# A change to a kernel

A Trainium2 kernel in raw Bass. Each change is traced through the code before it is run; then its result is given, and at the end why.

## The inputs

From the reference program:

~~~python
kernel_name = 'mk_gnn_resnorm_d2_gnn_r8_e5390e'
_drawn_inputs = setup_inputs
def setup_inputs(seed: int=0):
    np.random.seed(seed)
    _w = jnp.asarray
    def _rec_inputs():
        import jax
        import jax.numpy as jnp
        _gk = jax.random.key(seed)
        x = -0.000202 + 1 * jax.random.normal(jax.random.fold_in(_gk, 1), (6250, 128), jnp.float32)
        _s = jax.random.randint(jax.random.fold_in(_gk, 2), (100000,), 0, 6250, jnp.int32)
        _d = jax.random.randint(jax.random.fold_in(_gk, 3), (100000,), 0, 6250, jnp.int32)
        _loop = jnp.arange(6250, dtype=jnp.int32)
        src = jnp.concatenate([_s, _d, _loop])
        dst = jnp.concatenate([_d, _s, _loop])
        _o = jnp.argsort(dst, stable=True)
        src = src[_o]
        dst = dst[_o]
        edge_weight = jax.random.uniform(jax.random.fold_in(_gk, 13), (206250,), jnp.float32, 0.0, 1)
        return (x, src, dst, edge_weight)
    x, src, dst, edge_weight = _rec_inputs()
    def _L0_gnn_setup():
        import jax, jax.numpy as jnp
        import numpy as np
        N_NODES = 6250
        N_EDGES = 200000
        IN_CH = 128
        HEAD = 8
        OUT_CH = 16
        LEAKY_ALPHA = 0.3
        key = jax.random.key(seed)
        k1, k2, k3, k4, k5, k6 = jax.random.split(key, 6)
        x = jax.random.normal(k1, (N_NODES, IN_CH), dtype=jnp.float32)
        w1 = jax.random.normal(k2, (IN_CH, HEAD * OUT_CH), dtype=jnp.float32) * (1.0 / np.sqrt(IN_CH))
        w2 = jax.random.normal(k3, (IN_CH, HEAD * OUT_CH), dtype=jnp.float32) * (1.0 / np.sqrt(IN_CH))
        a = jax.random.normal(k4, (1, HEAD * OUT_CH), dtype=jnp.float32) * 0.1
        src = jax.random.randint(k5, (N_EDGES,), 0, N_NODES, dtype=jnp.int32)
        tgt = jax.random.randint(k6, (N_EDGES,), 0, N_NODES, dtype=jnp.int32)
        return {'x': x, 'w1': w1, 'w2': w2, 'a': a, 'src': src, 'tgt': tgt}
    _L0_gnn_all = _L0_gnn_setup()
    _L0_gnn_in = {k: v for k, v in _L0_gnn_all.items() if k in ('w1', 'w2', 'a')}
    del _L0_gnn_all
    def _L1_gnn_setup():
        import jax, jax.numpy as jnp
        import numpy as np
        N_NODES = 1250
        N_EDGES = 80000
        FEAT_DIM = 128
        AGG_STRENGTH = 0.3
        EPS = 1e-08
        key = jax.random.key(seed)
        k1, k2, k3, k4 = jax.random.split(key, 4)
        features = jax.random.normal(k1, (N_NODES, FEAT_DIM), dtype=jnp.float32)
        edge_weights = jax.random.uniform(k2, (N_EDGES,), dtype=jnp.float32)
        src = jax.random.randint(k3, (N_EDGES,), 0, N_NODES, dtype=jnp.int32)
        tgt = jax.random.randint(k4, (N_EDGES,), 0, N_NODES, dtype=jnp.int32)
        edges = jnp.stack([src, tgt], axis=1)
        return {'features': features, 'edge_weights': edge_weights, 'edges': edges}
    _L1_gnn_all = _L1_gnn_setup()
    _L1_gnn_in = {k: v for k, v in _L1_gnn_all.items() if k in ()}
    del _L1_gnn_all
    return {'x': x, 'src': src, 'dst': dst, 'edge_weight': edge_weight, 'L0_gnn_w1': _L0_gnn_in['w1'], 'L0_gnn_w2': _L0_gnn_in['w2'], 'L0_gnn_a': _L0_gnn_in['a']}
def setup_inputs(seed=0):
    import zlib
    import numpy as np
    out = dict(_drawn_inputs(seed))
    spreads = {}
    factors = {}
    for name, (base, spread) in spreads.items():
        noise = np.random.default_rng([zlib.crc32(name.encode()), seed]).standard_normal(out[name].shape)
        drawn = base * np.exp(spread * noise) if base else spread * noise
        out[name] = jnp.asarray(drawn.astype(out[name].dtype))
    for name, factor in factors.items():
        out[name] = (out[name] * factor).astype(out[name].dtype)
    return out
~~~

## The kernel

This version passes the check below. Parts that the changes do not touch are left out, as marked.

~~~python
import concourse.bass as bass
from concourse import mybir
from contextlib import ExitStack
def graph_kernel(nc, x, src, dst, edge_weight, w1, w2, a, out):
    fp32, bf16, i32, i16 = mybir.dt.float32, mybir.dt.bfloat16, mybir.dt.int32, mybir.dt.int16
    ALU, ACT, AX = mybir.AluOpType, mybir.ActivationFunctionType, mybir.AxisListType
    ds = bass.ds
    P = 128
    N, C = x.shape
    E = src.shape[0]
    HEADS, CH = 8, 16
    SLOPE, MIX = 0.3, 0.3
    EPS_COUNT, EPS_NORM = 1e-8, 1e-5
    ET, NT = -(-E // P), -(-N // P)
    K = 16
    NG = -(-(ET + NT - 1) // K)
    NS = NG * K
    SM = NS // P
    NA = NT + 1
    B, J = 4, K // 4
    RING = 4
    QW = NS // 4
    FULL_E, TAIL_E = E // P, E % P
    FULL_N, TAIL_N = N // P, N % P
    WX = C + HEADS
    W1 = C + 1
    SLOTS = K + 1
    BIG = 1e30
    NO_NODE = 1000000
    CT = 7
    CHUNKS = NT // CT
    ACT_TILES = 4
    XB = 4
    BLOCKS = -(-NT // XB)
    assert NS % P == 0 and NT % CT == 0 and K * HEADS == P and TAIL_E and TAIL_N
    assert NG % RING == 0 and BLOCKS * XB <= RING * K
    def dram(name, shape, dt):
        return nc.dram_tensor(name, shape, dt, kind="Internal").ap()
# ... lines 39 to 45 left out
    with ctx:
        def sb(name, shape, dt=fp32):
            return ctx.enter_context(nc.sbuf_tensor(name, shape, dt))
        def ps(name, shape=(P, 512), dt=fp32):
            return ctx.enter_context(nc.psum_tensor(name, list(shape), dt))
        def sem(name):
            return ctx.enter_context(nc.semaphore(name))
        def sems(names):
            return [sem(n) for n in names.split()]
        neg_iota = sb("neg_iota", [P, P])
        tile_no = sb("tile_no", [P, SM])
        step_no = sb("step_no", [P, SM])
        ident = sb("ident", [P, P])
# ... lines 59 to 77 left out
        S = sb("S", [P, RING * K, P])
# ... lines 79 to 83 left out
        rescale = sb("rescale", [P, 2, HEADS])
        ST = sb("ST", [P, 2, B * P])
        weighted = sb("weighted", [P, B * P])
        scan_a = sb("scan_a", [P, P])
        scan_b = sb("scan_b", [P, P])
        last_max = sb("last_max", [1, HEADS, SLOTS])
        first_max = sb("first_max", [1, HEADS, SLOTS])
        up = sb("up", [1, HEADS, SLOTS])
        down = sb("down", [1, HEADS, SLOTS])
        updown = sb("updown", [1, 2, P])
        shift = sb("shift", [1, 2, HEADS])
        below = sb("below", [P, P])
        stats = sb("stats", [P, CT, 6])
        mv = sb("mv", [P, 2, CT, 2])
        rstd = sb("rstd", [P, 2, 3, CT])
        small = sb("small", [P, 4, SM])
        w12 = logits[:, :, :, :].rearrange("p r h k -> p (r h k)")[:, 0:2 * WX].rearrange("p (a w) -> p a w", a=2)
        a_rep = scan_a
        tab_f = weighted[:, :].rearrange("p (a q e) -> p a q e", a=2, q=2)
# ... lines 103 to 107 left out
        TR = 8
# ... lines 109 to 117 left out
        psA = ps("psA")
        psB = ps("psB")
# ... lines 120 to 128 left out
        tab_ready, tab_ps, tab_out, local_out = sems("tab_ready tab_ps tab_out local_out")
        locals_out, prev_in, starts_out, next_in, through_out = sems(
            "locals_out prev_in starts_out next_in through_out")
        starts_made, through_made, node_tiles_ready = sems("starts_made through_made node_tiles_ready")
        idx_ready, neg_ready = sems("idx_ready neg_ready")
        rows_in = [[sem(f"rows_in{p}{j}") for j in range(J)] for p in range(RING)]
        flags_in = [sem("flags_in0"), sem("flags_in1")]
        square_done, S_ready, ST_ps, ST_sb, U_ready, relu_done, reduced, logits_ready = sems(
            "square_done S_ready ST_ps ST_sb U_ready relu_done reduced logits_ready")
        logitsT, scan1, scan2, rows_ps, rows_sb, scan_up, updown_sb, updown_ps, scan3, scan4, maxT = sems(
            "logitsT scan1 scan2 rows_ps rows_sb scan_up updown_sb updown_ps scan3 scan4 maxT")
        shift1, shift2, below_ready, weights_ready, rescale_ps, rescale_log, rescale_sb, rescaled = sems(
            "shift1 shift2 below_ready weights_ready rescale_ps rescale_log rescale_sb rescaled")
        msg_ready, sums_ps, added = sems("msg_ready sums_ps added")
        idx1_ready, local1_ready, S1_ready, sums1_ps, added1 = sems(
            "idx1_ready local1_ready S1_ready sums1_ps added1")
        rows1_in = [[sem(f"rows1_in{p}{j}") for j in range(J)] for p in range(RING)]
        fin_merged, fin_v, fin_stats, fin_var, fin_std, fin_rs, fin_act, fin_dve = (
            [sem(f"{n}{rnd}") for rnd in range(2)] for n in
            "fin_merged fin_v fin_stats fin_var fin_std fin_rs fin_act fin_dve".split())
# ... lines 149 to 151 left out
        def number(G):
            return G[0] * RING + G[1]
        def half(G):
            return G[0] * (RING // 2) + G[1] // 2
        def lap(G):
            return G[0] + G[1] // RING
        def slot(G):
            return G[1] % RING * K
        def parity(G):
            return G[1] % 2
        def near(G, n):
            return G[0], G[1] + n
        def early(G, n):
            return isinstance(G[0], int) and number(G) < n
        def groups(engine, one):
            for g in range(RING):
                one((0, g))
            with engine.Fori(0, NG // RING - 1) as it:
                base = engine.snap(it + 1)
                for step in range(RING):
                    one((base, step))
        def last_group(n=0):
            return 0, NG - 1 + n
        def block_tiles(m):
            return range(m * XB, min(m * XB + XB, NT))
        def merge(engine, c, width, done):
            at = acc[:, c * CT:(c + 1) * CT, :, 0:width]
            engine.tensor_tensor(at[:, :, 0, :], at[:, :, 0, :], at[:, :, 1, :], ALU.add).then_inc(done, 1)
        @block.sync
        def _(sp):
# ... lines 182 to 291 left out
                def gather(G):
                    pool.wait_ge(ready, number(G) + 1)
                    for j in range(J):
                        if not early(G, RING):
                            pool.wait_ge(used, number(G) * (2 * J) + 2 * (j + 1 - RING * J))
                            pool.sem_inc(passed_by["pool"], 1)
                        for k in range(j * B, j * B + B):
                            pool.indirect_dma_start(rows[:, slot(G) + k, 0:width], None, table,
                                                    bass.IndirectOffsetOnAxis(ap=idx_g[:, slot(G) // K, k:k + 1], axis=0)) \
                                .then_inc(arrived[slot(G) // K][j], 16)
# ... lines 302 to 306 left out
        def _(pe):
# ... lines 308 to 310 left out
            def turn(m):
                if m >= 2:
                    pe.wait_ge(xT_sb, m - 1)
                for i, t in enumerate(block_tiles(m)):
                    tr = pe.transpose((psA, psB)[m % 2][:, i * P:i * P + P], x_sb[:, t, :], ident[:, :])
                tr.then_inc(xT_ps, 1)
            turn(0)
            for m in range(max(BLOCKS, SM)):
# ... lines 319 to 326 left out
                if m < BLOCKS:
                    pe.wait_ge(xT_sb, m + 1)
                    pe.wait_ge(w_ready, 2)
                    for i, t in enumerate(block_tiles(m)):
                        if t >= 2:
                            pe.wait_ge(h_sb[t % 2], 2 * (t // 2))
                        pe.matmul(psP[t % 2][:, 0:2 * WX], ST[:, m % 2, i * P:i * P + P],
                                  w12[:, :, :].rearrange("p a w -> p (a w)"), start=True, stop=True).then_inc(h_ps, 1)
                if m == SM - 1:
                    pe.wait_ge(tiles_row, 4)
# ... lines 337 to 340 left out
            for m in range(SM):
# ... lines 342 to 348 left out
                pe.transpose(bank[:, P:2 * P], local_s[:, m, :], ident[:, :])
                pe.transpose(bank[:, 2 * P:3 * P], tables[:, m % TR, 2, :].bitcast(fp32), ident[:, :]).then_inc(tab_ps, 1)
            def turn_S(G, j):
                b = number(G) * J + j
                pe.wait_ge(S_ready, b + 1)
                if not (early(G, 1) and j == 0):
                    pe.wait_ge(ST_sb, b)
                for k in range(B):
                    tr = pe.transpose(psT[:, k * P:k * P + P], S[:, slot(G) + j * B + k, :], ident[:, :])
                tr.then_inc(ST_ps, 1)
            tile_of = [0] * K
            def node_tiles(G):
                _, values = nc.values_load_multi_w_load_instructions(
                    node_tile_row[0:1, ds(number(G) * K, K)], [mybir.EngineType.PE], min_val=0, max_val=NA - 1,
                    skip_runtime_bounds_check_because="a step's node tile is at most NT")
                tile_of[:] = values
            def spread(G, j):
# ... lines 366 to 372 left out
                U = psU[j % 2]
# ... lines 374 to 384 left out
            def turn_logits(Q):
                q = number(Q)
                pe.wait_ge(logits_ready, q + 1)
                if not early(Q, 1):
                    pe.wait_ge(scan4, q)
                if not early(Q, 2):
                    pe.wait_ge(below_ready, q - 1)
                    pe.sem_inc(passed_by["pe"], 1)
                pe.transpose(psA[:, 0:P], logits[:, slot(Q) // K, :, :].rearrange("p h k -> p (h k)"), ident[:, :]).then_inc(logitsT, 1)
            def turn_ends(Q):
                q = number(Q)
                pe.wait_ge(scan2, q + 1)
                if not early(Q, 2):
                    pe.wait_ge(rescale_log, q - 1)
                pe.transpose(psB[0:1, 0:P], scan_b[:, P - 1:P], ident[:, :])
                pe.transpose(psB[0:1, P:2 * P], scan_b[:, 0:1], ident[:, :]).then_inc(rows_ps, 1)
            def turn_updown(Q):
                pe.wait_ge(updown_sb, number(Q) * 2 + 2)
                pe.sem_inc(passed_by["pe"], 1)
                pe.transpose(psB[:, 256:257], updown[0:1, 0, :], ident[0:1, 0:1])
                pe.transpose(psB[:, 257:258], updown[0:1, 1, :], ident[0:1, 0:1]).then_inc(updown_ps, 1)
            def turn_max(Q):
                pe.wait_ge(scan4, number(Q) + 1)
                if not early(Q, 1):
                    pe.wait_ge(below_ready, number(Q))
                    pe.sem_inc(passed_by["pe"], 1)
                pe.transpose(psA[:, P:2 * P], scan_b[:, :], ident[:, :]).then_inc(maxT, 1)
            def spread_shift(Q, more):
                if more:
                    pe.wait_ge(rows_sb, number(Q) * 3 + 6)
                    pe.sem_inc(passed_by["pe"], 1)
                pe.wait_ge(shift2, number(Q) + 1)
                pe.matmul(psB[:, 264:264 + HEADS], S[0:1, slot(Q), :], shift[0:1, 1, :], start=True, stop=True) \
                    .then_inc(rescale_ps, 1)
            def sums(Q, j):
                pe.wait_ge(msg_ready, number(Q) * J + (j + 1))
                for i in range(2):
                    n = (number(Q) * J + j) * 2 + i
                    if not (early(Q, 1) and j == 0):
                        pe.wait_ge(added, n * 2 - 2)
                    for e in range(2):
                        k = j * B + i * 2 + e
                        mm = pe.matmul(psP[i][:, e * 256:e * 256 + WX], S[:, slot(Q) + k, :], rows[:, slot(Q) + k, :],
                                       start=True, stop=True)
                    mm.then_inc(sums_ps, 1)
            def weave(G, spreads=True, chain=True, middle=True, summing=True):
                H, Q, O, L = (near(G, n) for n in (1, -1, -2, -3))
                for j in range(J):
                    if spreads:
                        if j == 0:
                            node_tiles(G)
                        turn_S(G if j + 1 < J else H, (j + 1) % J)
                        spread(G, j)
                    if j + 1 < J and summing:
                        sums(L, j + 1)
                    if j + 1 == J and middle:
                        sums(O, 0)
                    if j == 0 and chain:
                        turn_logits(Q)
                    if j == 0 and middle:
                        turn_max(O)
                    if j == 1 and chain:
                        turn_ends(Q)
                    if j == 2 and middle:
                        spread_shift(O, chain)
                    if j == 2 and chain:
                        turn_updown(Q)
# ... lines 452 to 473 left out
        def _(act):
            for m in range(BLOCKS):
                ts = block_tiles(m)
                act.wait_ge(xT_ps, m + 1)
                if m >= 2:
                    act.wait_ge(h_ps, block_tiles(m - 2)[-1] + 1)
                act.activation(ST[:, m % 2, 0:len(ts) * P], (psA, psB)[m % 2][:, 0:len(ts) * P], ACT.Copy).then_inc(xT_sb, 1)
                for i, t in enumerate(ts):
                    if t % 2 == 0:
                        act.wait_ge(h_ps, t + 1)
                        act.activation(rows[:, m * XB + i, :], psP[0][:, 0:WX], ACT.Copy).then_inc(h_sb[0], 1)
                        act.activation(hj[:, t, :], psP[0][:, WX:2 * WX], ACT.Copy).then_inc(h_sb[0], 1)
            def onehot(G, j):
                g = number(G)
                act.wait_ge(neg_ready, g + 1)
                if not early(G, RING):
                    act.wait_ge(sums_ps, g * (2 * J) + (2 * (j + 1) - 2 * RING * J))
                s0 = slot(G) + j * B
                for k in range(B):
                    op = act.activation(S[:, s0 + k, :], neg_iota[:, :], ACT.Square, scale=-1.0,
                                        bias=neg_local_g[:, parity(G), j * B + k:j * B + k + 1])
                op.then_inc(square_done, 1)
                act.wait_ge(square_done, g * J + (j + 1))
                act.activation(S[:, s0:s0 + B, :], S[:, s0:s0 + B, :], ACT.Relu, scale=-1.0, bias=one_col[:, :]).then_inc(S_ready, 1)
            def copy_ST(G, j):
                b = number(G) * J + j
                act.wait_ge(ST_ps, b + 1)
                if not (early(G, 1) and j < 2):
                    act.wait_ge(U_ready, b - 1)
                act.activation(ST[:, j % 2, :], psT[:, :], ACT.Copy).then_inc(ST_sb, 1)
            def exps(Q):
                q = number(Q)
                act.wait_ge(below_ready, q + 1)
                act.activation(rows[:, slot(Q):slot(Q) + K, C:WX].rearrange("p k h -> p h k"),
                               below[:, :].rearrange("p (h k) -> p h k", k=K), ACT.Exp).then_inc(weights_ready, 1)
            def exp_shift(Q):
                act.wait_ge(rescale_log, number(Q) + 1)
                act.activation(rescale[:, parity(Q), :], rescale[:, parity(Q), :], ACT.Exp).then_inc(rescale_sb, 1)
            def weave(G):
                H, O = near(G, 1), near(G, -2)
                copy_ST(G, 1)
                onehot(H, 0)
                copy_ST(G, 2)
                if not early(G, 2):
                    exps(O)
                onehot(H, 1)
                copy_ST(G, 3)
                onehot(H, 2)
                copy_ST(H, 0)
                if not early(G, 2):
                    exp_shift(O)
                onehot(H, 3)
            act.wait_ge(through_made, 2)
            act.wait_ge(starts_out, 32)
            for j in range(J):
                onehot((0, 0), j)
                if j == 0:
                    copy_ST((0, 0), 0)
            groups(act, weave)
            for n in (-1, 0):
                exps(last_group(n))
                exp_shift(last_group(n))
            for rnd in range(2):
                for c in range(CHUNKS + 1):
                    if c < CHUNKS:
                        act.wait_ge(fin_var[rnd], c + 1)
                        act.activation(rstd[:, c % 2, 0, :], mv[:, c % 2, :, 1], ACT.Sqrt, bias=eps_col[:, :]).then_inc(fin_std[rnd], 1)
                    if c >= 1:
                        act.wait_ge(fin_rs[rnd], c)
                        for i in range(ACT_TILES):
                            xt = x_sb[:, (c - 1) * CT + i, :]
# ... lines 545 to 547 left out
        def _(dve):
            dve.memset(x_sb[:, FULL_N:NT, :], 0.0).then_inc(fills, 1)
            dve.memset(eps_col[:, :], EPS_NORM).then_inc(fills, 1)
            dve.memset(one_col[:, :], 1.0).then_inc(fills, 1)
            dve.memset(small[:, 3, :], -BIG).then_inc(fills, 1)
            dve.memset(up[:, :, :], -BIG).then_inc(fills, 1)
            dve.memset(first_max[:, :, :], -BIG).then_inc(fills, 1)
            dve.wait_ge(last_in, 32)
            dve.wait_ge(consts, 7)
            dve.tensor_scalar(last_tile[:, :], last_dst[:, :], P.bit_length() - 1, None, ALU.logical_shift_right).then_inc(pre, 1)
            dve.wait_ge(pre, 1)
            dve.tensor_tensor(ends_at[:, :], last_tile[:, :], tile_no[:, :], ALU.add).then_inc(pre, 1)
            dve.wait_ge(pre, 2)
            def compare(c):
                if c >= 2:
                    dve.wait_ge(passed_used, c - 1)
                dve.tensor_scalar(passed[:, c % 2, :], iota, ends_at[:, c:c + 1], None, ALU.is_gt).then_inc(passed_ready, 1)
# ... lines 565 to 571 left out
            for i in range(2):
                dve.tensor_reduce(w12[:, i, C:WX], weighted[:, i * C:i * C + C].rearrange("p (h c) -> p h c", h=HEADS),
                                  AX.X, ALU.add).then_inc(pre, 1)
            dve.wait_ge(pre, 7)
            for i in range(2):
                dve.tensor_scalar(w12[:, i, C:WX], w12[:, i, C:WX], SLOPE, None, ALU.mult).then_inc(w_ready, 1)
            for m in range(max(BLOCKS, SM)):
                if m + 2 < SM:
# ... lines 580 to 584 left out
                if m < BLOCKS:
                    for i, t in enumerate(block_tiles(m)):
                        if t % 2:
                            dve.wait_ge(h_ps, t + 1)
                            dve.tensor_copy(rows[:, m * XB + i, :], psP[1][:, 0:WX]).then_inc(h_sb[1], 1)
                            dve.tensor_copy(hj[:, t, :], psP[1][:, WX:2 * WX]).then_inc(h_sb[1], 1)
            dve.wait_ge(tiles_row, 4)
            dve.tensor_tensor(node_tile_row[:, 0:NS], iota[0:1, :], edge_tile_row, ALU.subtract).then_inc(pre, 1)
            dve.wait_ge(col_ps, 1)
            dve.tensor_copy(edge_tile_col[:, :], psA[:, 0:SM]).then_inc(col_ready, 1)
            dve.tensor_tensor(first_node[:, :], step_no[:, :], psA[:, 0:SM], ALU.subtract).then_inc(pre, 1)
            dve.memset(node_tile_row[:, NS:NS + K], 0).then_inc(node_tiles_ready, 1)
            dve.wait_ge(pre, 8)
# ... lines 598 to 602 left out
            dve.memset(neg_local[:, NS:NS + K], 0.0).then_inc(fills, 1)
            dve.memset(through[:, :, :, :, :], -BIG).then_inc(fills, 1)
            dve.wait_ge(pre, 10)
            def spread_table(m):
                if m >= 2:
                    dve.wait_ge(tab_ps, m - 1)
                dve.wait_ge(table_in[m % TR], 16 * (m // TR + 1))
                dve.tensor_copy(tab_f[:, m % 2, 0, :], tables[:, m % TR, 0, :]).then_inc(tab_ready, 1)
                dve.tensor_scalar(local_s[:, m, :], tables[:, m % TR, 1, :], first_node[:, m:m + 1], None,
                                  ALU.subtract).then_inc(tab_ready, 1)
# ... lines 613 to 622 left out
            def next_idx(G, ready):
                dve.tensor_copy(idx_g[:, slot(G) // K, :], src_idx[:, ds(number(G) * K, K)]).then_inc(ready, 1)
            def next_local(G):
                dve.tensor_copy(neg_local_g[:, parity(G), :], neg_local[:, ds(number(G) * K, K)]).then_inc(neg_ready, 1)
            dve.wait_ge(tab_out, SM)
            dve.wait_ge(local_out, SM)
# ... lines 629 to 634 left out
            dve.wait_ge(pre, 11)
            dve.tensor_scalar(prev_s, prev_s, -BIG, None, ALU.mult).then_inc(starts_made, 1)
            dve.wait_ge(starts_made, 1)
            dve.tensor_reduce(first_node[:, :], prev_s[:, :, 1:P], AX.X, ALU.min).then_inc(pre, 1)
            dve.wait_ge(pre, 12)
            dve.tensor_tensor(small[:, 1, :], first_node[:, :], prev_s[:, :, 0], ALU.add).then_inc(through_made, 1)
            dve.wait_ge(next_in, 16)
            dve.tensor_tensor(small[:, 2, :], first_node[:, :], small[:, 0, :], ALU.add).then_inc(through_made, 1)
            def relu(G, j):
                b = number(G) * J + j
                if not (early(G, 1) and j == 0):
                    dve.wait_ge(reduced, b)
                dve.wait_ge(U_ready, b + 1)
                dve.scalar_tensor_tensor(out=weighted[:, :].rearrange("p (k c) -> p k c", k=B),
                                         in0=psU[j % 2][:, :].rearrange("p (k c) -> p k c", k=B), scalar=0.0,
                                         in1=a_relu[:, :].rearrange("p (o c) -> p o c", o=1).to_broadcast([P, B, C]),
                                         op0=ALU.max, op1=ALU.mult).then_inc(relu_done, 1)
            def reduce(G, j):
                dve.wait_ge(relu_done, number(G) * J + (j + 1))
                dve.tensor_reduce(logits[:, slot(G) // K, :, j * B:j * B + B].rearrange("p h k -> p k h"),
                                  weighted[:, :].rearrange("p (k h c) -> p k h c", k=B, h=HEADS), AX.X, ALU.add) \
                    .then_inc(reduced, 1)
            def add_linear(G):
                dve.wait_ge(reduced, number(G) * J + J)
                at = logits[:, slot(G) // K, :, :].rearrange("p h k -> p (h k)")
                dve.tensor_tensor(at, at, psL[:, 0:P], ALU.add).then_inc(logits_ready, 1)
            def flat(t, back=False):
                t = t.rearrange("o h s -> o (h s)")
                return t[:, ::-1] if back else t
            def scan_tiles(Q):
                q = number(Q)
                dve.wait_ge(flags_in[parity(Q)], (half(Q) + 1) * (16 * (2 * HEADS + 2)))
                dve.wait_ge(logitsT, q + 1)
                dve.tensor_tensor_scan(scan_a[:, :], starts[:, parity(Q), 0:P], psA[:, 0:P], -BIG, ALU.add, ALU.max).then_inc(scan1, 1)
                dve.wait_ge(scan1, q + 1)
                dve.tensor_tensor_scan(scan_b[:, ::-1], starts[:, parity(Q), 1:P + 1][:, ::-1], scan_a[:, ::-1], -BIG,
                                       ALU.add, ALU.max).then_inc(scan2, 1)
            def scan_group(Q):
                q = number(Q)
                dve.wait_ge(rows_ps, q + 1)
                dve.tensor_copy(last_max[:, :, 0:1], up[:, :, K:SLOTS]).then_inc(rows_sb, 1)
                dve.tensor_copy(last_max[:, :, 1:SLOTS], psB[0:1, 0:P].rearrange("o (h k) -> o h k", k=K)).then_inc(rows_sb, 1)
                dve.tensor_copy(first_max[:, :, 0:K], psB[0:1, P:2 * P].rearrange("o (h k) -> o h k", k=K)).then_inc(rows_sb, 1)
                dve.wait_ge(rows_sb, q * 3 + 3)
                dve.tensor_tensor_scan(flat(up[:, :, :]), flat(through[0:1, parity(Q), 0]), flat(last_max[:, :, :]), -BIG,
                                       ALU.add, ALU.max).then_inc(scan_up, 1)
                dve.tensor_tensor_scan(flat(down[:, :, :], True), flat(through[0:1, parity(Q), 1], True), flat(first_max[:, :, :], True),
                                       -BIG, ALU.add, ALU.max).then_inc(scan_up, 1)
                dve.wait_ge(scan_up, q * 2 + 2)
                dve.tensor_copy(updown[:, 0, :].rearrange("o (h k) -> o h k", k=K), up[:, :, 0:K]).then_inc(updown_sb, 1)
                dve.tensor_copy(updown[:, 1, :].rearrange("o (h k) -> o h k", k=K), down[:, :, 1:SLOTS]).then_inc(updown_sb, 1)
            def scan_again(Q):
                q = number(Q)
                dve.wait_ge(updown_ps, q + 1)
                dve.tensor_tensor_scan(scan_a[:, :], starts[:, parity(Q), 0:P], psA[:, 0:P], psB[:, 256:257], ALU.add, ALU.max).then_inc(scan3, 1)
                dve.wait_ge(scan3, q + 1)
                dve.tensor_tensor_scan(scan_b[:, ::-1], starts[:, parity(Q), 1:P + 1][:, ::-1], scan_a[:, ::-1], psB[:, 257:258],
                                       ALU.add, ALU.max).then_inc(scan4, 1)
            def subtract_max(Q):
                q = number(Q)
                dve.wait_ge(maxT, q + 1)
                dve.tensor_tensor(shift[:, 0, :], last_max[:, :, 0], psA[0:1, P:2 * P].rearrange("o (h k) -> o h k", k=K)[:, :, 0],
                                  ALU.subtract).then_inc(shift1, 1)
                if not early(Q, 1):
                    dve.wait_ge(weights_ready, q)
                dve.tensor_tensor(below[:, :], logits[:, slot(Q) // K, :, :].rearrange("p h k -> p (h k)"), psA[:, P:2 * P],
                                  ALU.subtract).then_inc(below_ready, 1)
                dve.wait_ge(shift1, q + 1)
                dve.tensor_scalar(shift[:, 1, :], shift[:, 0, :], 0.0, None, ALU.min).then_inc(shift2, 1)
            tile_of = [0] * K
            def node_tiles(G):
                _, values = nc.values_load_multi_w_load_instructions(
                    node_tile_row[0:1, ds(number(G) * K, K)], [mybir.EngineType.DVE], min_val=0, max_val=NA - 1,
                    skip_runtime_bounds_check_because="a step's node tile is at most NT")
                tile_of[:] = values
            def scale_first(Q):
                q = number(Q)
                dve.wait_ge(rescale_sb, q + 1)
                if not early(Q, 1):
                    dve.wait_ge(added, q * K)
                tile = ds(tile_of[0], 1)
                num = acc[:, tile, :, 0:C].rearrange("p o e (h c) -> p (o e) h c", h=HEADS)
                den = acc[:, tile, :, C:WX].rearrange("p o e h -> p (o e) h")
                dve.tensor_tensor(num, num, rescale[:, parity(Q), :].rearrange("p (e h o) -> p e h o", e=1, o=1).to_broadcast([P, 2, HEADS, CH]),
                                  ALU.mult).then_inc(rescaled, 1)
                dve.tensor_tensor(den, den, rescale[:, parity(Q), :].rearrange("p (e h) -> p e h", e=1).to_broadcast([P, 2, HEADS]),
                                  ALU.mult).then_inc(rescaled, 1)
            def messages(Q, j):
                if j == 0:
                    dve.wait_ge(weights_ready, number(Q) + 1)
                s0 = slot(Q) + j * B
                hi = rows[:, s0:s0 + B, 0:C].rearrange("p k (h c) -> p k h c", h=HEADS)
                dve.tensor_tensor(hi, hi, rows[:, s0:s0 + B, C:WX].rearrange("p k (h o) -> p k h o", o=1).to_broadcast([P, B, HEADS, CH]),
                                  ALU.mult).then_inc(msg_ready, 1)
            def add(Q, k, width, summed, done):
                q = number(Q)
                if k % 2 == 0:
                    dve.wait_ge(summed, q * (K // 2) + (k // 2 + 1))
                if not (early(Q, 1) and k < 2):
                    dve.wait_ge(done, q * K + (k - 1))
                at = acc[:, ds(tile_of[k], 1), k % 2, 0:width].rearrange("p o w -> p (o w)")
                dve.tensor_tensor(at, at, psP[k // 2 % 2][:, k % 2 * 256:k % 2 * 256 + width], ALU.add).then_inc(done, 1)
            def weave(G, spreads=True, chain=True, middle=True, summing=True):
                Q, O, L = (near(G, n) for n in (-1, -2, -3))
                if spreads:
                    next_idx(near(G, 3), idx_ready)
                    next_local(near(G, 1))
                for j in range(J):
                    if summing:
                        if j == 0:
                            node_tiles(L)
                            scale_first(L)
                            dve.wait_ge(rescaled, number(L) * 2 + 2)
                        for k in range(j * B, j * B + B):
                            add(L, k, WX, sums_ps, added)
                        if j == 0:
                            messages(L, 3)
                    if j == 1 and middle:
                        subtract_max(O)
                    if j == 1 and chain:
                        scan_tiles(Q)
                    if j == 2 and chain:
                        scan_group(Q)
                    if j == 3 and chain:
                        scan_again(Q)
                    if j == 3 and middle:
                        dve.wait_ge(rescale_ps, number(O) + 1)
                        dve.tensor_copy(rescale[:, parity(O), :], psB[:, 264:264 + HEADS]).then_inc(rescale_log, 1)
                    if j == 2 and middle:
                        messages(O, 0)
                        messages(O, 1)
                    if j == 3 and middle:
                        messages(O, 2)
                    if spreads:
                        relu(G, j)
                        reduce(G, j)
                if spreads:
                    add_linear(G)
            dve.wait_ge(fills2, 1)
            groups(dve, lambda G: weave(G, chain=not early(G, 1), middle=not early(G, 2), summing=not early(G, 3)))
            weave(last_group(1), spreads=False)
            weave(last_group(2), spreads=False, chain=False)
            weave(last_group(3), spreads=False, chain=False, middle=False)
            def final(rnd):
                v = fin_v[rnd]
                ops = 4 if rnd == 0 else 7
                for c in range(CHUNKS + 1):
                    if c < CHUNKS:
# ... lines 783 to 786 left out
                        if rnd == 0:
                            dve.tensor_scalar(f[:, 0], acc[:, tiles, 0, C:WX], 1e-30, None, ALU.max).then_inc(v, 1)
                            dve.wait_ge(v, n + 1)
                            dve.reciprocal(f[:, 1], f[:, 0]).then_inc(v, 1)
# ... lines 791 to 795 left out
                            dve.wait_ge(v, n + 3)
                            dve.tensor_tensor(x_sb[:, tiles, :], x_sb[:, tiles, :], w, ALU.add).then_inc(v, 1)
                        else:
                            count, top, part, inverse, keep, share = acc[:, tiles, 0, C], *(f[:, i, :, 0] for i in range(5))
                            dve.tensor_scalar(top, count, EPS_COUNT, None, ALU.max).then_inc(v, 1)
                            dve.tensor_scalar(part, count, EPS_COUNT, MIX, ALU.is_gt, ALU.mult).then_inc(v, 1)
                            dve.wait_ge(v, n + 2)
                            dve.reciprocal(inverse, top).then_inc(v, 1)
                            dve.tensor_scalar(keep, part, -1.0, 2.0, ALU.mult, ALU.add).then_inc(v, 1)
                            dve.wait_ge(v, n + 4)
                            dve.tensor_tensor(share, inverse, part, ALU.mult).then_inc(v, 1)
# ... lines 807 to 835 left out
            fin_inv = sems("fin_inv0 fin_inv1")
            dve.wait_ge(added, NS)
            final(0)
            dve.memset(acc[:, :, 0, :], 0.0).then_inc(acc1_zero, 1)
# ... lines 840 to 842 left out
            def onehot1(G, j):
                if not early(G, RING):
                    dve.wait_ge(sums1_ps, number(G) * (2 * J) + (2 * (j + 1) - 2 * RING * J))
                for k in range(j * B, j * B + B):
                    op = dve.tensor_scalar(S[:, slot(G) + k, :], neg_iota[:, :], neg_local_g[:, parity(G), k:k + 1],
                                           weight_g[:, parity(G), k:k + 1], ALU.is_equal, ALU.mult)
                op.then_inc(S1_ready, 1)
            def weave1(G):
                g = number(G)
                next_idx(near(G, 3), idx1_ready)
                dve.tensor_copy(neg_local_g[:, parity(G), :], neg_local[:, ds(g * K, K)]).then_inc(local1_ready, 1)
                dve.tensor_copy(weight_g[:, parity(G), :], weight[:, ds(g * K, K)]).then_inc(local1_ready, 1)
                node_tiles(G)
                dve.wait_ge(local1_ready, g * 2 + 2)
# ... lines 857 to 867 left out
_INS = ["x", "src", "dst", "edge_weight", "L0_gnn_w1", "L0_gnn_w2", "L0_gnn_a"]
def kernel(**inputs):
# ... lines 870 to 875 left out
    for name in _INS:
        v = _np.ascontiguousarray(inputs[name])
        arrays[f"in_{name}"] = v
        args.append(nc.dram_tensor(f"in_{name}", v.shape, _mybir.dt.from_np(v.dtype), kind="ExternalInput").ap())
    args.append(nc.dram_tensor("out_0", inputs["x"].shape, _mybir.dt.float32, kind="ExternalOutput").ap())
# ... lines 881 to 884 left out
~~~

## The check

Each version is built for the chip and then run in the instruction-level simulator with its race detector on. The run must end, and the outputs must be finite and agree with the reference within bounds. A version can fail by a data race, a semaphore race, a deadlock, NaN or inf, wrong values, a read of memory that it has not written, or a refusal by the build. The simulator fills memory that was never written with NaN and refuses most reads of bytes that still belong to an earlier tile. The race detector takes semaphore waits and drains, with what follows from them, as order. Queue order serves between TensorE's matmuls and transposes, except in the row-tile case below; on another engine it does not order a compute instruction's write after an earlier compute instruction's read, whatever the distance. It also counts as data races, when nothing orders them, two engines on one PSUM bank and 32-partition quadrant, reads included; two matmuls from different row tiles of one tiling mode into one bank and quadrant; and two Pool instructions in which different Q7 cores both read or both write the same 16 partitions, the cores being counted from each operand's start partition. A wait on an engine's compute instruction covers its earlier compute instructions. Most reads of SBUF or PSUM bytes last written under another tensor's name are refused, padding included.

## Change 1, to the kernel above

~~~diff
--- before.py
+++ after.py
@@ -90,7 +90,6 @@
         first_max = sb("first_max", [1, HEADS, SLOTS])
         up = sb("up", [1, HEADS, SLOTS])
         down = sb("down", [1, HEADS, SLOTS])
-        updown = sb("updown", [1, 2, P])
         shift = sb("shift", [1, 2, HEADS])
         below = sb("below", [P, P])
         stats = sb("stats", [P, CT, 6])
@@ -135,8 +134,8 @@
         flags_in = [sem("flags_in0"), sem("flags_in1")]
         square_done, S_ready, ST_ps, ST_sb, U_ready, relu_done, reduced, logits_ready = sems(
             "square_done S_ready ST_ps ST_sb U_ready relu_done reduced logits_ready")
-        logitsT, scan1, scan2, rows_ps, rows_sb, scan_up, updown_sb, updown_ps, scan3, scan4, maxT = sems(
-            "logitsT scan1 scan2 rows_ps rows_sb scan_up updown_sb updown_ps scan3 scan4 maxT")
+        logitsT, scan1, scan2, ends_ps, ends_sb, carry_sb, scan_up, updown_ps, scan3, scan4, maxT = sems(
+            "logitsT scan1 scan2 ends_ps ends_sb carry_sb scan_up updown_ps scan3 scan4 maxT")
         shift1, shift2, below_ready, weights_ready, rescale_ps, rescale_log, rescale_sb, rescaled = sems(
             "shift1 shift2 below_ready weights_ready rescale_ps rescale_log rescale_sb rescaled")
         msg_ready, sums_ps, added = sems("msg_ready sums_ps added")
@@ -397,12 +396,13 @@
                 if not early(Q, 2):
                     pe.wait_ge(rescale_log, q - 1)
                 pe.transpose(psB[0:1, 0:P], scan_b[:, P - 1:P], ident[:, :])
-                pe.transpose(psB[0:1, P:2 * P], scan_b[:, 0:1], ident[:, :]).then_inc(rows_ps, 1)
+                pe.transpose(psB[0:1, P:2 * P], scan_b[:, 0:1], ident[:, :]).then_inc(ends_ps, 1)
             def turn_updown(Q):
-                pe.wait_ge(updown_sb, number(Q) * 2 + 2)
+                pe.wait_ge(scan_up, number(Q) * 2 + 2)
                 pe.sem_inc(passed_by["pe"], 1)
-                pe.transpose(psB[:, 256:257], updown[0:1, 0, :], ident[0:1, 0:1])
-                pe.transpose(psB[:, 257:258], updown[0:1, 1, :], ident[0:1, 0:1]).then_inc(updown_ps, 1)
+                pe.matmul(psB[:, 256:257], up[0:1, :, 0:K], ident[0:1, 0:1], start=True, stop=True, skip_group_check=True)
+                pe.matmul(psB[:, 257:258], down[0:1, :, 1:SLOTS], ident[0:1, 0:1], start=True, stop=True,
+                          skip_group_check=True).then_inc(updown_ps, 1)
             def turn_max(Q):
                 pe.wait_ge(scan4, number(Q) + 1)
                 if not early(Q, 1):
@@ -411,7 +411,7 @@
                 pe.transpose(psA[:, P:2 * P], scan_b[:, :], ident[:, :]).then_inc(maxT, 1)
             def spread_shift(Q, more):
                 if more:
-                    pe.wait_ge(rows_sb, number(Q) * 3 + 6)
+                    pe.wait_ge(ends_sb, number(Q) * 2 + 4)
                     pe.sem_inc(passed_by["pe"], 1)
                 pe.wait_ge(shift2, number(Q) + 1)
                 pe.matmul(psB[:, 264:264 + HEADS], S[0:1, slot(Q), :], shift[0:1, 1, :], start=True, stop=True) \
@@ -506,16 +506,25 @@
                 act.wait_ge(below_ready, q + 1)
                 act.activation(rows[:, slot(Q):slot(Q) + K, C:WX].rearrange("p k h -> p h k"),
                                below[:, :].rearrange("p (h k) -> p h k", k=K), ACT.Exp).then_inc(weights_ready, 1)
+            def copy_ends(Q):
+                q = number(Q)
+                act.wait_ge(ends_ps, q + 1)
+                if not early(Q, 1):
+                    act.wait_ge(below_ready, q)
+                act.activation(last_max[:, :, 1:SLOTS], psB[0:1, 0:P].rearrange("o (h k) -> o h k", k=K), ACT.Copy).then_inc(ends_sb, 1)
+                act.activation(first_max[:, :, 0:K], psB[0:1, P:2 * P].rearrange("o (h k) -> o h k", k=K), ACT.Copy).then_inc(ends_sb, 1)
             def exp_shift(Q):
                 act.wait_ge(rescale_log, number(Q) + 1)
                 act.activation(rescale[:, parity(Q), :], rescale[:, parity(Q), :], ACT.Exp).then_inc(rescale_sb, 1)
             def weave(G):
-                H, O = near(G, 1), near(G, -2)
+                H, Q, O = near(G, 1), near(G, -1), near(G, -2)
                 copy_ST(G, 1)
                 onehot(H, 0)
                 copy_ST(G, 2)
                 if not early(G, 2):
                     exps(O)
+                if not early(G, 1):
+                    copy_ends(Q)
                 onehot(H, 1)
                 copy_ST(G, 3)
                 onehot(H, 2)
@@ -530,9 +539,11 @@
                 if j == 0:
                     copy_ST((0, 0), 0)
             groups(act, weave)
-            for n in (-1, 0):
-                exps(last_group(n))
-                exp_shift(last_group(n))
+            exps(last_group(-1))
+            copy_ends(last_group())
+            exp_shift(last_group(-1))
+            exps(last_group())
+            exp_shift(last_group())
             for rnd in range(2):
                 for c in range(CHUNKS + 1):
                     if c < CHUNKS:
@@ -661,35 +672,34 @@
             def flat(t, back=False):
                 t = t.rearrange("o h s -> o (h s)")
                 return t[:, ::-1] if back else t
-            def scan_tiles(Q):
+            def scan_tiles(Q, back):
                 q = number(Q)
-                dve.wait_ge(flags_in[parity(Q)], (half(Q) + 1) * (16 * (2 * HEADS + 2)))
-                dve.wait_ge(logitsT, q + 1)
-                dve.tensor_tensor_scan(scan_a[:, :], starts[:, parity(Q), 0:P], psA[:, 0:P], -BIG, ALU.add, ALU.max).then_inc(scan1, 1)
-                dve.wait_ge(scan1, q + 1)
-                dve.tensor_tensor_scan(scan_b[:, ::-1], starts[:, parity(Q), 1:P + 1][:, ::-1], scan_a[:, ::-1], -BIG,
-                                       ALU.add, ALU.max).then_inc(scan2, 1)
+                if not back:
+                    dve.wait_ge(flags_in[parity(Q)], (half(Q) + 1) * (16 * (2 * HEADS + 2)))
+                    dve.wait_ge(logitsT, q + 1)
+                    dve.tensor_tensor_scan(scan_a[:, :], starts[:, parity(Q), 0:P], psA[:, 0:P], -BIG, ALU.add, ALU.max).then_inc(scan1, 1)
+                else:
+                    dve.wait_ge(scan1, q + 1)
+                    dve.tensor_tensor_scan(scan_b[:, ::-1], starts[:, parity(Q), 1:P + 1][:, ::-1], scan_a[:, ::-1], -BIG,
+                                           ALU.add, ALU.max).then_inc(scan2, 1)
+            def carry(Q):
+                dve.tensor_copy(last_max[:, :, 0:1], up[:, :, K:SLOTS]).then_inc(carry_sb, 1)
             def scan_group(Q):
-                q = number(Q)
-                dve.wait_ge(rows_ps, q + 1)
-                dve.tensor_copy(last_max[:, :, 0:1], up[:, :, K:SLOTS]).then_inc(rows_sb, 1)
-                dve.tensor_copy(last_max[:, :, 1:SLOTS], psB[0:1, 0:P].rearrange("o (h k) -> o h k", k=K)).then_inc(rows_sb, 1)
-                dve.tensor_copy(first_max[:, :, 0:K], psB[0:1, P:2 * P].rearrange("o (h k) -> o h k", k=K)).then_inc(rows_sb, 1)
-                dve.wait_ge(rows_sb, q * 3 + 3)
+                dve.wait_ge(carry_sb, number(Q) + 1)
+                dve.wait_ge(ends_sb, number(Q) * 2 + 2)
                 dve.tensor_tensor_scan(flat(up[:, :, :]), flat(through[0:1, parity(Q), 0]), flat(last_max[:, :, :]), -BIG,
                                        ALU.add, ALU.max).then_inc(scan_up, 1)
                 dve.tensor_tensor_scan(flat(down[:, :, :], True), flat(through[0:1, parity(Q), 1], True), flat(first_max[:, :, :], True),
                                        -BIG, ALU.add, ALU.max).then_inc(scan_up, 1)
-                dve.wait_ge(scan_up, q * 2 + 2)
-                dve.tensor_copy(updown[:, 0, :].rearrange("o (h k) -> o h k", k=K), up[:, :, 0:K]).then_inc(updown_sb, 1)
-                dve.tensor_copy(updown[:, 1, :].rearrange("o (h k) -> o h k", k=K), down[:, :, 1:SLOTS]).then_inc(updown_sb, 1)
-            def scan_again(Q):
+            def scan_again(Q, back):
                 q = number(Q)
-                dve.wait_ge(updown_ps, q + 1)
-                dve.tensor_tensor_scan(scan_a[:, :], starts[:, parity(Q), 0:P], psA[:, 0:P], psB[:, 256:257], ALU.add, ALU.max).then_inc(scan3, 1)
-                dve.wait_ge(scan3, q + 1)
-                dve.tensor_tensor_scan(scan_b[:, ::-1], starts[:, parity(Q), 1:P + 1][:, ::-1], scan_a[:, ::-1], psB[:, 257:258],
-                                       ALU.add, ALU.max).then_inc(scan4, 1)
+                if not back:
+                    dve.wait_ge(updown_ps, q + 1)
+                    dve.tensor_tensor_scan(scan_a[:, :], starts[:, parity(Q), 0:P], psA[:, 0:P], psB[:, 256:257], ALU.add, ALU.max).then_inc(scan3, 1)
+                else:
+                    dve.wait_ge(scan3, q + 1)
+                    dve.tensor_tensor_scan(scan_b[:, ::-1], starts[:, parity(Q), 1:P + 1][:, ::-1], scan_a[:, ::-1], psB[:, 257:258],
+                                           ALU.add, ALU.max).then_inc(scan4, 1)
             def subtract_max(Q):
                 q = number(Q)
                 dve.wait_ge(maxT, q + 1)
@@ -701,6 +711,9 @@
                                   ALU.subtract).then_inc(below_ready, 1)
                 dve.wait_ge(shift1, q + 1)
                 dve.tensor_scalar(shift[:, 1, :], shift[:, 0, :], 0.0, None, ALU.min).then_inc(shift2, 1)
+            def copy_shift(Q):
+                dve.wait_ge(rescale_ps, number(Q) + 1)
+                dve.tensor_copy(rescale[:, parity(Q), :], psB[:, 264:264 + HEADS]).then_inc(rescale_log, 1)
             tile_of = [0] * K
             def node_tiles(G):
                 _, values = nc.values_load_multi_w_load_instructions(
@@ -736,38 +749,66 @@
                 dve.tensor_tensor(at, at, psP[k // 2 % 2][:, k % 2 * 256:k % 2 * 256 + width], ALU.add).then_inc(done, 1)
             def weave(G, spreads=True, chain=True, middle=True, summing=True):
                 Q, O, L = (near(G, n) for n in (-1, -2, -3))
+                def adds(j, i):
+                    if summing:
+                        add(L, j * B + 2 * i, WX, sums_ps, added)
+                        add(L, j * B + 2 * i + 1, WX, sums_ps, added)
+                if summing:
+                    scale_first(L)
                 if spreads:
                     next_idx(near(G, 3), idx_ready)
                     next_local(near(G, 1))
-                for j in range(J):
-                    if summing:
-                        if j == 0:
-                            node_tiles(L)
-                            scale_first(L)
-                            dve.wait_ge(rescaled, number(L) * 2 + 2)
-                        for k in range(j * B, j * B + B):
-                            add(L, k, WX, sums_ps, added)
-                        if j == 0:
-                            messages(L, 3)
-                    if j == 1 and middle:
-                        subtract_max(O)
-                    if j == 1 and chain:
-                        scan_tiles(Q)
-                    if j == 2 and chain:
-                        scan_group(Q)
-                    if j == 3 and chain:
-                        scan_again(Q)
-                    if j == 3 and middle:
-                        dve.wait_ge(rescale_ps, number(O) + 1)
-                        dve.tensor_copy(rescale[:, parity(O), :], psB[:, 264:264 + HEADS]).then_inc(rescale_log, 1)
-                    if j == 2 and middle:
-                        messages(O, 0)
-                        messages(O, 1)
-                    if j == 3 and middle:
-                        messages(O, 2)
-                    if spreads:
-                        relu(G, j)
-                        reduce(G, j)
+                if summing:
+                    dve.wait_ge(rescaled, number(L) * 2 + 2)
+                adds(0, 0)
+                if summing:
+                    messages(L, 3)
+                adds(0, 1)
+                if spreads:
+                    relu(G, 0)
+                adds(1, 0)
+                if spreads:
+                    reduce(G, 0)
+                if middle:
+                    subtract_max(O)
+                if chain:
+                    scan_tiles(Q, False)
+                adds(1, 1)
+                if chain:
+                    scan_tiles(Q, True)
+                    carry(Q)
+                if spreads:
+                    relu(G, 1)
+                adds(2, 0)
+                if spreads:
+                    reduce(G, 1)
+                if middle:
+                    messages(O, 0)
+                if chain:
+                    scan_group(Q)
+                adds(2, 1)
+                if spreads:
+                    relu(G, 2)
+                if middle:
+                    messages(O, 1)
+                if spreads:
+                    reduce(G, 2)
+                adds(3, 0)
+                if chain:
+                    scan_again(Q, False)
+                adds(3, 1)
+                if chain:
+                    scan_again(Q, True)
+                if middle:
+                    copy_shift(O)
+                if spreads:
+                    relu(G, 3)
+                if middle:
+                    messages(O, 2)
+                if spreads:
+                    reduce(G, 3)
+                if middle:
+                    node_tiles(O)
                 if spreads:
                     add_linear(G)
             dve.wait_ge(fills2, 1)
~~~

### Trace

1. Hunks in order.
 - The SBUF tensor `updown` is deleted.
 - Semaphores `rows_ps`, `rows_sb`, `updown_sb` become `ends_ps`, `ends_sb`, `carry_sb`.
 - PE: `turn_ends` increments `ends_ps`. `turn_updown` waits on `scan_up` and uses two matmuls from `up` and `down` into `psB` columns 256 and 257. `spread_shift` waits on `ends_sb`.
 - ACT: new `copy_ends(Q)` copies `psB` row 0 into `last_max[1:]` and `first_max[0:K]`; the tail is unrolled and gains `copy_ends(last_group())`.
 - DVE: `scan_tiles` and `scan_again` are split, `carry` and `copy_shift` are new, and `scan_group` no longer copies.
 - DVE `weave` is flattened: `scale_first(L)` comes first, and `node_tiles(O)` comes near the end of the previous weave instead of `node_tiles(L)` at its start.

2. Semaphore counts for the ends. `copy_ends` adds 2 to `ends_sb` per group. `scan_group` waits for `number(Q) * 2 + 2`: 2 at group 0, 208 at group 103. `spread_shift(O, chain)` waits for `number(O) * 2 + 4`, which is Q's pair. With E = 206250, ET = 1612 and NT = 49, so NG = 104. At the weave for 104, O = 102 gives 208, supplied by the ACT tail's `copy_ends(last_group())`. At 105 `more` is false. The counts agree.

3. Can `psB` collide between ACT and another engine? `turn_ends(Q)` first waits `rescale_log >= q - 1`, which covers DVE's `copy_shift` of q-2 and, with it, the earlier `scan_again` reads of q-1. ACT then reads after `ends_ps`. The next PE write is `spread_shift(O)`, behind `ends_sb`. DVE reads columns 256 and 257 only after `updown_ps`, later than `ends_sb`. No two engines overlap in the bank.

4. Does ACT overwrite `last_max` or `first_max` while DVE still reads them? `copy_ends(Q)` waits `below_ready >= q`, raised by `subtract_max(q-1)`, which DVE issues after `scan_group(q-1)`; a wait on an engine's compute instruction covers its earlier compute instructions. For Q = 0 there is no earlier reader. Columns 1 to 16 belong to ACT and column 0 to `carry`, so those writes are disjoint.

5. The waits that went with the removed copies. `dve.wait_ge(scan_up, ...)` is gone from DVE. `carry(Q)` reads `up` written by `scan_group(q-1)`. Between them `scan_again(q-1)` waits `updown_ps`, which PE raises after its own wait `scan_up >= 2*number(Q)+2`; that path orders the read. The same path frees `up` and `down` for rewriting after PE's matmuls. `carry` writing column 0 follows the read in `subtract_max`, which is closed by `dve.wait_ge(shift1, q + 1)`. `scan_group` rewriting `up` after `carry` read it is closed by `carry_sb`.

6. Are the new matmuls legal? Operands start at partition 0, contract over one row, and yield 128 by 1 in fp32 PSUM. The stationary view is `[1, 8, 16]` with a row stride of 17, which one access pattern can express. The Trainium skill says `first_mm` clears bits and not data over the bank, so the other `psB` columns survive. Multiplying by `ident[0:1, 0:1]` keeps the value. `up` is filled by a memset and then the scan; `down` is scanned in full before use.

7. Scan temporaries in the split order. `scan_a` is rewritten in `scan_tiles(Q, False)` after `subtract_max(O)` waited `maxT`, which PE raises after `scan4`; the last reader of `scan_a` raised `scan4`. `scan_b` is rewritten after the same `maxT`, covering PE's read. `weighted` keeps its alternation: each `relu` waits `reduced`, each `reduce` waits `relu_done`.

8. Deadlock, middle weave G, L = G-3.
 - `adds(0,0)` needs `sums(L,0)`, issued by PE in the previous weave. PE's `sums(L,1)` needs `added` 16L+2, then 16L+4, met by `adds(0,0)` and `adds(0,1)`. `adds(1,0)` follows.
 - `turn_ends(Q)` follows `sums(L,2)`, which needs 16L+6 and 16L+8; DVE does both `adds(1,*)` before `scan_tiles(Q, True)`.
 - ACT's `copy_ends` follows `copy_ST(G,2)` and `exps(O)`, whose `below_ready` comes before `scan_tiles`.
 - PE's `sums(L,3)` needs 16L+10 and 16L+12; `adds(2,1)` needs no PE sums after `sums(L,2)`, and stands on DVE behind `scan_group(Q)`, which waits for `copy_ends(Q)`.
 - `turn_updown` needs `scan_up`, issued before `adds(2,1)`.
 No cycle shows. The body of `spread` is mostly left out, its own waits and increments with it; they are taken to fit this order.

9. `rescale`: `copy_shift(O)` writes parity of O. The last reader of that parity is `scale_first(G-4)` in the previous weave, followed by the `rescaled` wait. `exp_shift(L)` ran in ACT's previous weave, so `scale_first(L)` at the head can proceed.

10. `node_tiles` moved: which registers does `tile_of` name at each trace point? `node_tiles` does `tile_of[:] = values`, a Python list changed when the code is traced. Unrolled: G=2 loads group 0, G=3 uses it and ends by loading group 1 into a value set, called A here. `groups` then traces the `Fori` body once, with four steps.
 - Step 0 traces `scale_first(L)` and all its adds with `tile_of` = A, then loads set B0.
 - Step 1 uses B0 and loads B1; step 2 uses B1 and loads B2; step 3 uses B2 and loads B3.
 - B3 is used by no traced instruction inside the body.

11. Running the loop. First trip, base = 1: step 0 is G = 4, L = 1, and A holds group 1: right. Second trip, base = 2: step 0 is G = 8, L = 5. The emitted instruction still names A, loaded before the loop for group 1; group 5's tiles sit in B3. Last trip, base = 25: G = 100, L = 97, again A. The epilogue weave 104 uses B3, group 101: right. So groups 5, 9, ..., 97 are added at group 1's tiles, unless the builder happens to give B3 the physical registers of A. No printed line requests that: `tile_of` is not carried through the loop. In the old code `node_tiles(L)` was inside the same step as its uses, so this could not arise.

12. Size of the error. Edges sorted by target give about 33 edge tiles per node tile, so group 1 (steps 16 to 31) lies at about node tile 0, and group 97 at about tile 47. `add` would pile 24 groups' sums onto tile 0 and leave them missing at their own tiles; `scale_first` would rescale the wrong tile too. Indices stay within `max_val=NA - 1`, so no bound is broken. `final(0)` divides by a denominator floored at 1e-30, so values stay finite, but many nodes lack messages.

13. Weighing. Ordering, banks and counts close on printed lines. The loop-carried tile registers do not: under fresh registers per load the result is finite and wrong from group 5 on. The remaining doubt is register reuse inside the builder, which could align A and B3. Forecast: the run ends, with wrong values.

Verdict before the run: it gives wrong values (chance of passing: 27 in 100).

### Result

The version was refused by the build.

~~~text
AssertionError: matmul: the stationary operand (lhsT) lowers to [[136, 1], [17, 8], [1, 16]], which must be a [K, M] pattern with exactly one free dimension (got 3 dims including the partition dim); slice or rearrange lhsT so its free dims merge (the compiler back end: "RHS AP can only have one free dimension")
  line 167, in groups: one((0, g))
  line 454, in <lambda>: groups(pe, lambda G: weave(G, chain=not early(G, 1), middle=not early(G, 2), summing=not early(G, 3)))
  line 451, in weave: turn_updown(Q)
  line 403, in turn_updown: pe.matmul(psB[:, 256:257], up[0:1, :, 0:K], ident[0:1, 0:1], start=True, stop=True, skip_group_check=True)
~~~

## Trying a fix

The message concerns the first matmul in `turn_updown`. Its stationary operand `up[0:1, :, 0:K]` lowers to `[[136, 1], [17, 8], [1, 16]]`: one partition with a row of 8 * 17 = 136 elements, then eight heads 17 apart, then 16 slots 1 apart. Sixteen slots do not reach the next head, so the two free dims cannot merge, and a stationary operand may have only one. Step 6 wrongly accepted this view. The change set it off by deleting `updown`, where the slots lay as 128 contiguous elements. `down[0:1, :, 1:SLOTS]` has the same strides and would be refused next. A repair can supply contiguous rows. Slicing cannot drop each head's extra slot, so the two packing copies return in `scan_group`, with their waits; the other parts of the change stay.

~~~diff
--- before.py
+++ after.py
@@ -91,4 +91,5 @@
         up = sb("up", [1, HEADS, SLOTS])
         down = sb("down", [1, HEADS, SLOTS])
+        updown = sb("updown", [1, 2, P])
         shift = sb("shift", [1, 2, HEADS])
         below = sb("below", [P, P])
@@ -135,6 +136,6 @@
         square_done, S_ready, ST_ps, ST_sb, U_ready, relu_done, reduced, logits_ready = sems(
             "square_done S_ready ST_ps ST_sb U_ready relu_done reduced logits_ready")
-        logitsT, scan1, scan2, ends_ps, ends_sb, carry_sb, scan_up, updown_ps, scan3, scan4, maxT = sems(
-            "logitsT scan1 scan2 ends_ps ends_sb carry_sb scan_up updown_ps scan3 scan4 maxT")
+        logitsT, scan1, scan2, ends_ps, ends_sb, carry_sb, scan_up, updown_sb, updown_ps, scan3, scan4, maxT = sems(
+            "logitsT scan1 scan2 ends_ps ends_sb carry_sb scan_up updown_sb updown_ps scan3 scan4 maxT")
         shift1, shift2, below_ready, weights_ready, rescale_ps, rescale_log, rescale_sb, rescaled = sems(
             "shift1 shift2 below_ready weights_ready rescale_ps rescale_log rescale_sb rescaled")
@@ -399,9 +400,8 @@
                 pe.transpose(psB[0:1, P:2 * P], scan_b[:, 0:1], ident[:, :]).then_inc(ends_ps, 1)
             def turn_updown(Q):
-                pe.wait_ge(scan_up, number(Q) * 2 + 2)
+                pe.wait_ge(updown_sb, number(Q) * 2 + 2)
                 pe.sem_inc(passed_by["pe"], 1)
-                pe.matmul(psB[:, 256:257], up[0:1, :, 0:K], ident[0:1, 0:1], start=True, stop=True, skip_group_check=True)
-                pe.matmul(psB[:, 257:258], down[0:1, :, 1:SLOTS], ident[0:1, 0:1], start=True, stop=True,
-                          skip_group_check=True).then_inc(updown_ps, 1)
+                pe.transpose(psB[:, 256:257], updown[0:1, 0, :], ident[0:1, 0:1])
+                pe.transpose(psB[:, 257:258], updown[0:1, 1, :], ident[0:1, 0:1]).then_inc(updown_ps, 1)
             def turn_max(Q):
                 pe.wait_ge(scan4, number(Q) + 1)
@@ -692,4 +692,7 @@
                 dve.tensor_tensor_scan(flat(down[:, :, :], True), flat(through[0:1, parity(Q), 1], True), flat(first_max[:, :, :], True),
                                        -BIG, ALU.add, ALU.max).then_inc(scan_up, 1)
+                dve.wait_ge(scan_up, number(Q) * 2 + 2)
+                dve.tensor_copy(updown[:, 0, :].rearrange("o (h k) -> o h k", k=K), up[:, :, 0:K]).then_inc(updown_sb, 1)
+                dve.tensor_copy(updown[:, 1, :].rearrange("o (h k) -> o h k", k=K), down[:, :, 1:SLOTS]).then_inc(updown_sb, 1)
             def scan_again(Q, back):
                 q = number(Q)
~~~

Both transposes read one contiguous row of 128, as in the passing kernel, so this refusal goes. The wait on `scan_up` orders the copies after the scans, two increments per group feed `updown_sb`, and `updown_ps` frees `updown` before the next group's copies. One more semaphore than in the passing kernel is a small risk. The larger one was hidden: step 11's `tile_of` across the loop is right only if the last load reuses the registers of A. Chance of passing: 50 in 100.

The patched version gave wrong values.

~~~text
output 0 (6250, 128): relative error 1.000e-01 (under 2e-2 is asked for); farthest at (2964, 42): -2.255544900894165 for 0.05060097202658653
~~~

### A second try, on top of the first

The first fault is gone: the version now builds and ends, and the fault that it hid shows as wrong values with no race. Steps 10 to 12 found it: `tile_of` is a Python list, so step 0 of the `Fori` body keeps the registers loaded before the loop. The farthest element fits. Row 2964 lies in node tile 23; at about 33 edge tiles per node tile, its steps run from about 782 to 815. Group 49, steps 784 to 799, holds about half of them, and 49 is in the series 5, 9, ..., 97. The change set this off by moving `node_tiles` to the previous weave's end. A repair can load each group's tiles in the traced step that uses them: `node_tiles(L)` returns before `scale_first(L)` and the early load goes.

~~~diff
--- before.py
+++ after.py
@@ -758,4 +758,5 @@
                         add(L, j * B + 2 * i + 1, WX, sums_ps, added)
                 if summing:
+                    node_tiles(L)
                     scale_first(L)
                 if spreads:
@@ -811,6 +812,4 @@
                 if spreads:
                     reduce(G, 3)
-                if middle:
-                    node_tiles(O)
                 if spreads:
                     add_linear(G)
~~~

Every traced weave with `summing` now loads the tiles of its own L just before `scale_first(L)` and the adds, from G = 3 through the epilogue's 106, so no value crosses the loop's back edge. The load reads `node_tile_row`, finished before the loop, and touches no semaphore, so order and counts stay. The remaining risk is a second source of wrong values in the reordered chain; the copies and scans recount correctly, so it weighs little. Chance of passing: 88 in 100.

The patched version passed the check.

The patched version passes, so the contiguous `updown` rows and `node_tiles(L)` in its own weave suffice; it was not run on a chip. The second run, with only the first patch, tests those rows against the refusal alone. Both edits cure their faults. Given up are PE's direct read of `up` and `down`, the removal of the two DVE copies, and the early tile load. The registers that A and B3 received are not shown.

## Why change 1 failed

The deciding rule comes from the message: a matmul's stationary operand must be a [K, M] pattern whose free dimensions merge into one. In the kernel before the change, DVE's packing into `updown` protected this place.

The second fault has its own rule: a Python list that holds loaded values is updated when the code is traced, not on each trip of the `Fori` loop. An instruction in the body keeps the registers that the list named when it was traced, so a loaded value that changes from trip to trip must be put into those same registers before its uses on each trip. A load that stands ahead of its uses in the same trip is sure to do so. In the kernel before the change, `node_tiles(L)` before `scale_first(L)` in one weave did that.

On a chip. The build refuses this version, so no program exists and nothing reaches a chip.

On a chip. The build refuses this version, so no program exists and nothing reaches a chip.

The trace in hindsight. Step 6 went wrong: "a row stride of 17, which one access pattern can express". It had the right stride but tested it against access patterns in general, not against a matmul's stationary operand. The printed lines showed the risk: the deleted `updown` copies did exactly that packing before PE read it.

Steps 10 to 13 found a real fault that the refusal hid. With the first one mended the run ended with wrong values, as step 13 forecast, and loading the tiles in their own weave cured it. The verdict missed only that the build would stop earlier.

In step 12, 1660 steps over 49 tiles is about 34 each, so group 97, from step 1552, lies near tile 45, not 47.

To carry over. When a change feeds a sliced multi-dimensional tensor straight to a matmul as the stationary operand, write out its [step, count] list and check that the free dimensions merge into one. Ask whether a deleted copy was there to pack it. When a load moves to an earlier step of a loop, ask which value the first step of the traced body holds on the second trip.
